# A change to a kernel

A Trainium2 kernel in raw Bass. Each change is traced through the code before it is run; then its result is given, and at the end why.

## The inputs

From the reference program:

~~~python
kernel_name = 'mk_conv_preact_d4_conv_nhwc32_r2_df3bb2'
~~~

The reference program's inputs, by name, type and shape:

~~~text
x: float32 [32, 32, 32, 32]
L0_conv_weight: float32 [1, 32, 32, 32, 32, 9]
L0_conv_bias_p: float32 [1, 32, 32, 32]
L0_conv_gamma: float32 [32]
L0_conv_beta: float32 [32]
L1_conv_weights: float32 [32, 32, 32, 32, 3, 3]
L2_conv_weight: float32 [1, 32, 32, 32, 32, 9]
L2_conv_bias_p: float32 [1, 32, 32, 32]
L2_conv_gamma: float32 [32]
L2_conv_beta: float32 [32]
L3_conv_weight: float32 [32, 32, 560, 32]
L3_conv_idx_a: int32 [496]
L3_conv_idx_b: int32 [496]
~~~

## The kernel

This version passes the check below. Parts that the changes do not touch are left out, as marked.

~~~python
from contextlib import ExitStack
import concourse.bass as bass
from concourse import mybir
F32 = mybir.dt.float32
F16 = mybir.dt.float16
BF16 = mybir.dt.bfloat16
I32 = mybir.dt.int32
ALU = mybir.AluOpType
ACT = mybir.ActivationFunctionType
X = mybir.AxisListType.X
P = 128
B = C = H = W = 32
G = 4
V = 32 // G
U = 32
ROW = V * B
STATE = U * ROW
TAPS = 3
KC = TAPS * C
CHUNK = V * G * TAPS * C
PAD = U + 2
UC = 2
RING = 4
ACT_ABS = 640
NCHUNK = 8
CU = U // NCHUNK
GN_COUNT = C * H * 2
BN_COUNT = B * H * W
GN_EPS = 1e-5
BN_EPS = 1e-5
HALF_SCALE = 1024.0
PAIRS = W * (W - 1) // 2
FEATS = 2 * W + PAIRS
PT = 4
TILED = PT * P
SQUARES = TILED - PAIRS
REST = W - SQUARES
C4 = 4
NK = V * C // C4
POS = G * C4
FCOL = POS * B
PART = C * B
KPART = C // C4
GROUP = 4
NGROUP = NK // GROUP
WSLOTS = 6
WSTEP = PT * POS * W
OWN = C * W
FSLOTS = 6
LSLOTS = 3
TILES = NK * PT
SIGNS_AFTER = (5, 7)
WEIGHTS_AFTER = (1, 6, 7)
ROWS_AFTER = 5
X_PIECES = 5
MASKS = 2
def build(nc, x, w_conv, bias, gamma_beta, w_pairs, w_own, w_square, mats, sel_rows, sel_index, out):
    ctx = ExitStack()
    with ctx:
        def sb(name, shape, dt):
            return ctx.enter_context(nc.sbuf_tensor(name, shape, dt))
        def sem(name):
            return ctx.enter_context(nc.semaphore(name))
        def sems(name, n):
            return [sem(f"{name}{i}") for i in range(n)]
        state_a = sb("state_a", [P, STATE], F32)
        state_b = sb("state_b", [P, STATE], F32)
        work = sb("work", [P, 2 * STATE], F32)
        norm = work[:, 0:STATE]
        norm16 = norm.bitcast(F16)
        WIN = UC * PAD * B
        window = [work[0:KC, STATE + n * WIN:STATE + (n + 1) * WIN] for n in range(2)]
        SPARE = STATE + 2 * WIN
# ... lines 74 to 78 left out
        wring = sb("wring", [P, RING, CHUNK], F32)
        signs = sb("signs", [P, 2, CHUNK], F16)
# ... lines 81 to 86 left out
        mean, rstd, tmp_a, tmp_b = (stats[:, n, :] for n in range(2, 6))
        PAIR = ROW // 2
# ... lines 89 to 94 left out
        row_sums = sb("row_sums", [P, U * V], F32)
# ... lines 96 to 98 left out
        relu_sums = sb("relu_sums", [P, NCHUNK], F32)
        sel = sb("sel", [P, TILED], F16)
        row_id = sb("row_id", [P, 1], F32)
        xn = work[:, 0:2 * PART].rearrange("p (s n) -> p s n", s=2)
        xsq = work[:, 2 * PART:4 * PART].rearrange("p (s n) -> p s n", s=2)
        parts = work[:, 4 * PART:8 * PART].bitcast(F16).rearrange("p (s g n) -> p s g n", s=2, g=G)
        own_w = work[:, STATE:STATE + 4 * OWN].rearrange("p (s k n) -> p s k n", s=2, k=2)
        hi_lo = signs.rearrange("p s n -> p (s n)")[:, 0:4 * PART].rearrange("p (s k n) -> p s k n", s=2, k=2)
        wpairs = wring.rearrange("p s n -> p (s n)")[:, 0:WSLOTS * WSTEP].rearrange("p (s n) -> p s n", s=WSLOTS)
        feats = state_b[:, 0:FSLOTS * FCOL].rearrange("p (s n) -> p s n", s=FSLOTS)
        left = state_b[:, FSLOTS * FCOL:(FSLOTS + LSLOTS) * FCOL].rearrange("p (s n) -> p s n", s=LSLOTS)
        psum = ctx.enter_context(nc.psum_tensor("psum", [P, 8, 512], F32))
        image = nc.dram_tensor("image", (C, PAD, PAD, B), I32, kind="Internal").ap()
        x_in = sems("x_in", NCHUNK)
        consts_in = sem("consts_in")
# ... lines 114 to 118 left out
        signs_made = sem("signs_made")
        sums_cleared = sem("sums_cleared")
        abs_made = sem("abs_made")
# ... lines 122 to 129 left out
        xn_made = sems("xn_made", 4)
# ... lines 131 to 153 left out
        centred = sem("centred")
        hi_split = sem("hi_split")
        lo_split = sem("lo_split")
        squared = sem("squared")
        parts_in = sems("parts_in", 2)
        pairs_in = sems("pairs_in", WSLOTS)
        own_zeroed = sem("own_zeroed")
        own_in = sems("own_in", 2)
        own_used = sem("own_used")
        gathered = sem("gathered")
        left_made = sem("left_made")
        feats_made = sem("feats_made")
        mixed = sem("mixed")
        result_made = sem("result_made")
        out_sem = sem("out_sem")
        block = ctx.enter_context(nc.Block())
        states = [(state_a, state_b), (state_a, state_b), (state_b, state_a)]
        def rows(t, c):
            return t[:, c * CU * ROW:(c + 1) * CU * ROW]
        @block.sync
        def _(sp):
            def load_weights(layer, u, slot):
                sp.dma_start(wring[0:KC, slot, :], w_conv[layer][u]).then_inc(w_in[slot], 16)
            def load_pairs(k):
                sp.dma_start(wpairs[:, k % WSLOTS, :], w_pairs[k]).then_inc(pairs_in[k % WSLOTS], 16)
            def load_own(i):
                sp.dma_start(own_w[:, i % 2, 0, :], w_own[i]).then_inc(own_in[i % 2], 16)
                for g in range(G):
                    sp.dma_start(own_w[g * W + SQUARES:(g + 1) * W, i % 2, 1, :], w_square[i, g]).then_inc(own_in[i % 2], 16)
            def load_rows(n, u, taps=range(1, TAPS)):
                for tap in taps:
                    sp.dma_start(window[n][tap * C:(tap + 1) * C, :].bitcast(I32),
                                 image[:, bass.ds(u + tap, UC), :, :].rearrange("c u v b -> c (u v b)")
                                 ).then_inc(window_in[n], 16)
            for c in range(NCHUNK):
                sp.dma_start(rows(state_a, c), rows(x, c)).then_inc(x_in[c], 16)
            sp.dma_start(mats_sb[:, :, :], mats).then_inc(mats_in, 16)
            for s in range(RING):
# ... lines 192 to 199 left out
            for layer in range(3):
# ... lines 201 to 205 left out
                def slot_used(u):
                    if layer == 1:
                        sp.wait_ge(conv_done, U * layer + u + 1)
                    else:
                        sp.wait_ge(signs_made, U * (layer // 2) + u + 1)
                        sp.wait_ge(abs_made, U * (layer // 2) + u + 1)
                def next_weights(u, s):
                    slot_used(u)
                    load_weights(layer, u + RING, s)
                def next_rows(u, it, s):
                    sp.wait_ge(tile_free[s // 2], it + ((U // UC // 2 - 1) * layer + 1))
                    load_rows(s // 2, u + 1 + UC)
# ... lines 218 to 245 left out
                for s in range(RING):
# ... lines 247 to 249 left out
                    else:
                        for k in range(WSLOTS):
                            if (WSTEP * (k + 1) - 1) // CHUNK == s:
                                load_pairs(k)
            sp.wait_ge(own_zeroed, 1)
            for i in range(2):
                load_own(i)
            for k in range(NK):
                sp.wait_ge(mixed, PT * (k + 1))
                if k + WSLOTS < NK:
                    load_pairs(k + WSLOTS)
                if k % KPART == 1 and 2 <= k // KPART + 1 < V:
                    sp.wait_ge(own_used, k // KPART * (KPART // GROUP))
                    load_own(k // KPART + 1)
                if k % GROUP == 1 and k > GROUP:
                    sp.wait_ge(result_made, k // GROUP)
                    cols = slice((k // GROUP - 1) * GROUP * C4 * B, k // GROUP * GROUP * C4 * B)
                    sp.dma_start(out[:, cols], state_a[:, cols]).then_inc(out_sem, 16)
            sp.wait_ge(result_made, NGROUP)
            cols = slice((NGROUP - 1) * GROUP * C4 * B, NGROUP * GROUP * C4 * B)
            sp.dma_start(out[:, cols], state_a[:, cols]).then_inc(out_sem, 16)
            sp.wait_ge(out_sem, 16 * NGROUP)
        @block.gpsimd
        def _(pool):
            pool.memset(zeros, 0.0).then_inc(zeros_set, 1)
            for n, (dst, src) in enumerate([(gb_sb[:, :], gamma_beta),
                                            (bias_sb[0][:, :], bias[0]), (bias_sb[1][:, :], bias[1]),
                                            (sel_i, sel_index), (row_id[:, :], sel_rows)]):
                pool.dma_start(dst, src).then_inc(consts_in, 16)
            tiles = U // UC // 2
            def copy_rows(n, other_done, reload=True):
                pool.wait_ge(window_in[1 - n], other_done)
                if reload:
                    pool.tensor_tensor(spare, zeros[0:1, 0:1], zeros[0:1, 0:1], ALU.add).then_inc(tile_free[n], 1)
                pool.tensor_copy(window[n][0:C, :], window[1 - n][(TAPS - 1) * C:KC, :]).then_inc(window_in[n], 16)
            for layer in range(3):
                copy_rows(1, 16 * TAPS * (tiles * layer + 1), reload=False)
                with pool.Fori(0, tiles - 1) as it:
                    for n in range(2):
                        pool.wait_ge(conv_done, it * RING + (U * layer + UC * (n + 1)))
                        copy_rows(n, it * (16 * TAPS) + 16 * TAPS * (tiles * layer + 1 + n))
            pool.wait_ge(conv_done, 3 * U)
            for n in range(2):
                last = pool.memset(own_w[:, n, 1, :], 0.0)
            last.then_inc(own_zeroed, 1)
            def spread(i):
                pool.wait_ge(hi_split, i + 1)
                pool.wait_ge(lo_split, i + 1)
                if i >= 2:
                    pool.wait_ge(gathered, (i - 1) * KPART * PT)
                for k in range(2):
                    for g in range(G):
                        for side in range(2):
                            first = (2 * side + k) * W
                            pool.dma_start(parts[first:first + W, i % 2, g, :],
                                           hi_lo[g * W:(g + 1) * W, i % 2, k, :]).then_inc(parts_in[i % 2], 16)
            m_op, r_op = (t[:, 0:B].unsqueeze(1).to_broadcast([P, C, B]) for t in (mean, rstd))
            spread(0)
            for i in range(1, V):
                if i >= 2:
                    pool.wait_ge(own_used, (i - 1) * (KPART // GROUP))
                    pool.wait_ge(squared, i - 1)
                    pool.wait_ge(hi_split, i - 1)
                    pool.wait_ge(lo_split, i - 1)
                dst, src = (t.rearrange("p (c b) -> p c b", b=B) for t in (xn[:, i % 2, :], state_a[:, i * PART:(i + 1) * PART]))
                pool.tensor_tensor(dst, src, m_op, ALU.subtract).then_inc(centred, 1)
                pool.wait_ge(centred, i)
                pool.tensor_tensor(dst, dst, r_op, ALU.mult).then_inc(xn_made[3], 1)
                spread(i)
        CONSTS = 16 * 5
        @block.scalar
        def _(act):
            chain = [0]
            def link(ins):
                chain[0] += 1
                ins.then_inc(act_chain, 1)
            def square(layer):
                st, scratch = states[layer]
                for c in range(NCHUNK):
                    if layer == 0:
                        act.wait_ge(x_in[c], 16)
                    else:
                        act.wait_ge(state_done[0], c + 1)
                    act.activation(rows(scratch, c), rows(st, c), ACT.Square).then_inc(squares[layer], 1)
            def take_root(out, inv, nth):
                act.wait_ge(inverse, nth)
                act.activation(out, inv, ACT.Sqrt).then_inc(root, 1)
            def signs_of(s):
                act.activation(signs[0:KC, s % 2, :], wring[0:KC, s, :], ACT.Sign).then_inc(signs_made, 1)
            def magnitudes(m, u, col, s, width):
                act.wait_ge(signs_made, u + U * m)
                return act.activation(unused[:, 0:width], wring[0:KC, s, CHUNK - width:CHUNK], ACT.Abs,
                                      accum_out=abs_sums[0:KC, col])
            def all_magnitudes(m, u):
                if u or m:
                    act.wait_ge(abs_made, U * m + u)
                act.activation(unused, wring[0:KC, u, :], ACT.Abs,
                               accum_out=abs_sums[0:KC, u:u + 1]).then_inc(abs_made, 1)
            for layer in range(3):
                st, scratch = states[layer]
# ... lines 350 to 366 left out
                    def square_u(u, s):
                        act.wait_ge(bank_free, u + (RING + U * layer + 1))
                        act.activation(u_squared[s], scratch[:, bass.ds(u * ROW, ROW)],
                                       ACT.Square).then_inc(u_row_squared, 1)
# ... lines 371 to 380 left out
                for c in range(NCHUNK):
                    act.wait_ge(xn_made[layer], c + 1)
                    us = slice(c * CU, (c + 1) * CU)
                    act.activation(hi[:, us], t[:, us], ACT.Copy).then_inc(hi_made[layer], 1)
                    if c < RING - 1:
                        act.wait_ge(w_in[c + 1], 16 * (8 * layer + 1))
                        all_magnitudes(m, c + 1)
                    if c in SIGNS_AFTER:
                        u = 2 + SIGNS_AFTER.index(c)
                        act.wait_ge(conv_done, U * layer + u - 1)
                        signs_of(u)
                def square_row(u, col):
                    if m or not isinstance(u, int) or u:
                        act.wait_ge(rows_squared, u + U * m)
                    act.wait_ge(bank_free, u + (RING + U * layer + 1))
                    act.activation(tmp_b[:, 0:ROW], scratch[:, bass.ds(u * ROW, ROW)], ACT.Square,
                                   accum_out=square_sums[:, col]).then_inc(rows_squared, 1)
                for u in range(RING - 2):
                    square_row(u, slice(u, u + 1))
# ... lines 400 to 416 left out
            for i in range(V):
                act.wait_ge(transposed, i + 1)
                act.activation(norm[:, i * 1024:(i + 1) * 1024], state_a[:, i * 1024:(i + 1) * 1024],
                               ACT.Square).then_inc(squares[3], 1)
            take_root(rstd[:, 0:B], tmp_a[:, 0:B], 6)
            def high_and_square(i):
                act.wait_ge(xn_made[3], i + 1)
                if i >= 2:
                    act.wait_ge(parts_in[i % 2], 16 * 4 * G * (i // 2))
                act.activation(hi_lo[:, i % 2, 0, :], xn[:, i % 2, :], ACT.Copy, scale=HALF_SCALE).then_inc(hi_split, 1)
                if i >= 2:
                    act.wait_ge(own_used, (i - 1) * (KPART // GROUP))
                act.activation(xsq[:, i % 2, :], xn[:, i % 2, :], ACT.Square).then_inc(squared, 1)
            high_and_square(0)
            for n in range(TILES):
                if n % (KPART * PT) == KPART * PT // 4 and n // (KPART * PT) + 1 < V:
                    high_and_square(n // (KPART * PT) + 1)
                act.wait_ge(gathered, n + 1)
                if n >= LSLOTS:
                    act.wait_ge(feats_made, n - LSLOTS + 1)
                act.activation(left[:, n % LSLOTS, :], psum[:, 2 * (n % 3), :], ACT.Copy,
                               scale=1.0 / HALF_SCALE / HALF_SCALE).then_inc(left_made, 1)
        @block.vector
        def _(dve):
            chain = [0]
            def link(ins):
                chain[0] += 1
                ins.then_inc(dve_chain, 1)
                dve.wait_ge(dve_chain, chain[0])
            def inverse_root(out, var, tmp, eps, nth):
                link(dve.tensor_scalar(var, var, eps, None, ALU.add))
                dve.reciprocal(tmp, var).then_inc(inverse, 1)
                dve.wait_ge(root, nth)
                link(dve.tensor_tensor(tmp, out, out, ALU.mult))
                link(dve.tensor_tensor(tmp, tmp, var, ALU.mult))
                link(dve.tensor_scalar(tmp, tmp, -0.5, 1.5, ALU.mult, ALU.add))
                link(dve.tensor_tensor(out, out, tmp, ALU.mult))
            dve.memset(sc[:, :], 0.0).then_inc(bank_free, RING)
            dve.memset(abs_sums[:, :], 0.0).then_inc(sums_cleared, 1)
            def pairs_of_v(t):
                return t.rearrange("p (u r) -> p r u", r=ROW)
            def pairs_of_u(t):
                return t.rearrange("p (u k b) -> p u b k", u=U // 2, b=B)
            for layer in range(3):
                st, scratch = states[layer]
                by_v = layer < 2
                if by_v:
                    half = U // 2 * ROW
                    if layer == 0:
                        for c in range(X_PIECES):
                            dve.wait_ge(x_in[c], 16)
                        dve.tensor_reduce(x_front, pairs_of_v(st[:, 0:X_PIECES * CU * ROW]), X, ALU.add).then_inc(gn_red[0], 1)
                    for h in range(2):
                        dve.wait_ge(squares[layer], NCHUNK // 2 * (h + 1))
# ... lines 471 to 473 left out
                    dve.wait_ge(gn_acc[layer], 1)
                    dve.tensor_copy(red[:, 0, 0:ROW], psum[:, 4, 0:ROW]).then_inc(gn_red[layer], 1)
                dve.wait_ge(gn_sums[layer], 1)
                if by_v:
                    def each(t):
                        return t[:, 0:PAIR].rearrange("p (q b) -> p q b", b=B)
                    def both(t):
                        return t[:, 0:ROW].rearrange("p (q t b) -> p q t b", t=2, b=B)
# ... lines 482 to 552 left out
                def evacuate(u, s):
                    dve.wait_ge(conv_done, u + (U * layer + 1))
                    raw = scratch[:, bass.ds(u * ROW, ROW)].rearrange("p (v b) -> p v b", b=B)
                    dve.tensor_reduce(raw, psum[:, s, :].rearrange("p (v k b) -> p v b k", k=2, b=B), X,
                                      ALU.add).then_inc(bank_free, 1)
                    dve.wait_ge(bank_free, u + (RING + U * layer + 1))
                    dve.tensor_reduce(row_sums[:, bass.ds(u * V, V)], raw, X, ALU.add).then_inc(rows_summed, 1)
# ... lines 560 to 595 left out
                for c in range(NCHUNK):
                    y = rows(scratch, c).rearrange("p (r b) -> p r b", b=B)
                    off = offset[:, c * CU * V:(c + 1) * CU * V].unsqueeze(2).to_broadcast([P, CU * V, B])
                    dve.scalar_tensor_tensor(y, y, sc[:, 25:26], off, ALU.mult, ALU.add).then_inc(bn_affine[m], 1)
                for c in range(MASKS):
                    dve.wait_ge(relu_made[m], c + 1)
                    dve.tensor_scalar(rows(scratch, c), rows(scratch, c), 0.0, None, ALU.is_gt).then_inc(masked[m], 1)
                dve.wait_ge(relu_made[m], NCHUNK)
                dve.tensor_reduce(sc[:, 13:14], relu_sums[:, :], X, ALU.add).then_inc(relu_red[m], 1)
                dve.wait_ge(relu_total[m], 1)
                link(dve.tensor_scalar(sc[:, 14:15], psum[:, 4, 24:25], 1.0 / (BN_COUNT * C), None, ALU.mult))
                for c in range(NCHUNK):
# ... lines 608 to 611 left out
                    dve.scalar_tensor_tensor(rows(st, c), rows(scratch, c), sc[:, 14:15], rows(st, c),
                                             ALU.mult, ALU.add).then_inc(state_done[layer], 1)
            dve.wait_ge(state_done[2], NCHUNK)
            old = state_b[:, :].rearrange("p (w i b) -> p i b w", w=W, b=B)
# ... lines 616 to 620 left out
            dve.tensor_reduce(red[:, 1, 0:B], norm.rearrange("p (r b) -> p b r", b=B), X,
                              ALU.add).then_inc(gn_red[3], 1)
            dve.wait_ge(gn_acc[3], 1)
            link(dve.tensor_reduce(red[:, 0, 0:B], psum[:, 4, :].rearrange("p (c b) -> p b c", b=B), X, ALU.add))
# ... lines 625 to 632 left out
            link(dve.tensor_tensor(first, old, m_op, ALU.subtract))
            dve.tensor_tensor(first, first, r_op, ALU.mult).then_inc(xn_made[3], 1)
            def low(i):
                dve.wait_ge(xn_made[3], i + 1)
                dve.wait_ge(hi_split, i + 1)
                dve.scalar_tensor_tensor(hi_lo[:, i % 2, 1, :], xn[:, i % 2, :], HALF_SCALE, hi_lo[:, i % 2, 0, :],
                                         ALU.mult, ALU.subtract).then_inc(lo_split, 1)
            def add_result(grp):
                dve.wait_ge(mixed, (grp + 1) * GROUP * PT)
                cols = slice(grp * GROUP * C4 * B, (grp + 1) * GROUP * C4 * B)
                dve.tensor_tensor(state_a[:, cols], psum[:, 6 + grp % 2, :], state_a[:, cols], ALU.add
                                  ).then_inc(result_made, 1)
            low(0)
            for n in range(TILES):
                if n % (KPART * PT) == KPART * PT // 4 + 2 and n // (KPART * PT) + 1 < V:
                    low(n // (KPART * PT) + 1)
                if n % (GROUP * PT) == PT and n > PT:
                    add_result(n // (GROUP * PT) - 1)
                dve.wait_ge(left_made, n + 1)
                if n >= FSLOTS:
                    dve.wait_ge(mixed, n - FSLOTS + 1)
                dve.tensor_tensor(feats[:, n % FSLOTS, :], psum[:, 2 * (n % 3) + 1, :], left[:, n % LSLOTS, :],
                                  ALU.mult).then_inc(feats_made, 1)
            add_result(NGROUP - 1)
        @block.tensor
        def _(pe):
            pe.wait_ge(mats_in, 16)
            for layer in range(3):
                st, scratch = states[layer]
                by_v = layer < 2
                if by_v:
# ... lines 664 to 672 left out
                    if layer == 0:
                        pe.wait_ge(gn_red[0], 1)
                        last = pe.matmul(psum[:, 4, 0:ROW], in_quadrant, x_front, start=False, stop=True)
                    last.then_inc(gn_acc[layer], 1)
                    pe.wait_ge(gn_red[layer], 4 if layer == 0 else 3)
                    for side in range(2):
                        views = [red[:, side, h * ROW:(h + 1) * ROW].rearrange("p (q t b) -> p q t b", t=2, b=B)[:, :, t, :]
# ... lines 680 to 683 left out
                else:
                    early = U // 2 - 2
                    for pairs, need in ((slice(0, early), 2 * early), (slice(early, U // 2), U)):
                        pe.wait_ge(u_row_summed, need)
                        for side in range(2):
                            for t in range(2):
                                r = (u_sums, u_squares)[side].rearrange("p (u t b) -> p u t b", t=2, b=B)[:, pairs, t, :]
                                last = pe.matmul(psum[:, 5 + side, pairs.start * B:pairs.stop * B], everywhere, r,
                                                 start=(t == 0), stop=(t == 1))
                last.then_inc(gn_sums[layer], 1)
                binary = layer != 1
                cols = 2 * B if binary else B
                with pe.Fori(0, U // RING) as it:
                    for s in range(RING):
                        if s % UC == 0:
                            pe.wait_ge(window_in[s // UC], it * (16 * TAPS) + 16 * TAPS * (8 * layer + 1))
                        if binary:
                            pe.wait_ge(signs_made, it * RING + (U * (layer // 2) + s + 1))
                            wt = signs[0:KC, s % 2, :]
                        else:
# ... lines 704 to 717 left out
                        else:
                            wt = wt.rearrange("p (v t m) -> p v t m", v=V, t=TAPS)
                            pe.wait_ge(bank_free, it * RING + (RING + U * layer + s - 1))
                            for v in range(V):
                                for t in range(TAPS):
                                    bank = s % 2 * 2 + v // (V // 2)
                                    col = v % (V // 2) * G * cols
                                    last = pe.matmul(psum[:, bank, col:col + G * cols], wt[:, v, t, :],
# ... lines 726 to 728 left out
                                                     skip_group_check=True)
                        last.then_inc(conv_done, 1)
                if not binary:
                    continue
                m = layer // 2
                pe.wait_ge(abs_red[m], 1)
                pe.matmul(psum[:, 4, 0:1], everywhere[0:KC, :], abs_sum[0:KC, :], start=True, stop=True).then_inc(abs_total[m], 1)
                pe.wait_ge(bn_sums_in[m], 1)
                pe.matmul(psum[:, 4, 8:10], same_channel, sc[:, 2:4], start=True, stop=True).then_inc(bn_sums[m], 1)
                pe.wait_ge(relu_red[m], 1)
                pe.matmul(psum[:, 4, 24:25], everywhere, sc[:, 13:14], start=True, stop=True).then_inc(relu_total[m], 1)
            for i in range(V):
                pe.wait_ge(transposed, i + 1)
                for h in range(2):
                    last = pe.matmul(psum[:, 4, :], same_pair, state_a[:, (2 * i + h) * 512:(2 * i + h + 1) * 512],
                                     start=(i == 0 and h == 0), stop=(i == V - 1 and h == 1))
            last.then_inc(gn_acc[3], 1)
            pe.wait_ge(gn_red[3], 1)
            pe.matmul(psum[:, 5, 0:B], same_pair, red[:, 1, 0:B], start=True, stop=True).then_inc(gn_sums[3], 1)
            pe.wait_ge(sel_made, 1)
            def gather(n):
                i, cq = n // PT // KPART, n // PT % KPART
                if n % (KPART * PT) == 0:
                    pe.wait_ge(parts_in[i % 2], 16 * 4 * G * (i // 2 + 1))
                if n >= 3:
                    pe.wait_ge(feats_made, n - 2)
                t = n % PT
                for side in range(2):
                    half = slice(side * 2 * W, (side + 1) * 2 * W)
                    last = pe.matmul(psum[:, 2 * (n % 3) + side, :], sel[half, t * P:(t + 1) * P],
                                     parts[half, i % 2, :, cq * C4 * B:(cq + 1) * C4 * B], start=True, stop=True)
                last.then_inc(gathered, 1)
            def own_terms(grp):
                i, first = grp // (KPART // GROUP), grp % (KPART // GROUP) * GROUP * C4
                if grp >= 2:
                    pe.wait_ge(result_made, grp - 1)
                if first == 0:
                    pe.wait_ge(own_in[i % 2], 16 * (1 + G) * (i // 2 + 1))
                    pe.wait_ge(squared, i + 1)
                for k in range(2):
                    for c in range(first, first + GROUP * C4):
                        for g in range(G):
                            q = slice(g * W, (g + 1) * W)
                            last = pe.matmul(psum[q, 6 + grp % 2, (c - first) * B:(c - first + 1) * B],
                                             own_w[q, i % 2, k, c * W:(c + 1) * W], (xn, xsq)[k][q, i % 2, c * B:(c + 1) * B],
                                             start=(k == 0 and c == first), stop=False, skip_group_check=True)
                last.then_inc(own_used, 1)
            def mix(n):
                k, t = n // PT, n % PT
                grp, s = k // GROUP, k % GROUP
                if t == 0:
                    pe.wait_ge(pairs_in[k % WSLOTS], 16 * (k // WSLOTS + 1))
                pe.wait_ge(feats_made, n + 1)
                wt = wpairs[:, k % WSLOTS, :].rearrange("p (t c g o) -> p t c g o", t=PT, c=C4, g=G)
                f = feats[:, n % FSLOTS, :].rearrange("p (g c b) -> p g c b", g=G, c=C4)
                for c in range(C4):
                    for g in range(G):
                        col = (s * C4 + c) * B
                        last = pe.matmul(psum[g * W:(g + 1) * W, 6 + grp % 2, col:col + B], wt[:, t, c, g, :], f[:, g, c, :],
                                         start=False, stop=(s == GROUP - 1 and t == PT - 1), skip_group_check=True)
                last.then_inc(mixed, 1)
            for n in range(2):
                gather(n)
            for n in range(0, TILES, 2):
                if n % (GROUP * PT) == 0:
                    own_terms(n // (GROUP * PT))
                for m in range(n + 2, min(n + 4, TILES)):
                    gather(m)
                for m in range(n, n + 2):
                    mix(m)
def _rearranged(np, inputs):
    x = inputs["x"]
    xs = x.reshape(B, C, H, G, V).transpose(3, 1, 2, 4, 0).reshape(P, STATE)
    w0 = inputs["L0_conv_weight"].reshape(C, C, H, G, V, TAPS, TAPS)
    w0 = w0.transpose(2, 5, 1, 4, 3, 6, 0).reshape(U, KC, CHUNK)
    w1 = inputs["L1_conv_weights"].reshape(G, V, W, C, C, TAPS, TAPS)
    w1 = w1.transpose(2, 5, 4, 1, 6, 0, 3).reshape(U, KC, CHUNK)
    w2 = inputs["L2_conv_weight"].reshape(C, C, G, V, W, TAPS, TAPS)
    w2 = w2.transpose(4, 6, 1, 3, 2, 5, 0).reshape(U, KC, CHUNK)
    b0 = inputs["L0_conv_bias_p"].reshape(C, H, G, V).transpose(2, 0, 1, 3).reshape(P, U * V)
    b2 = inputs["L2_conv_bias_p"].reshape(C, G, V, W).transpose(1, 0, 3, 2).reshape(P, U * V)
    gb = np.stack([np.tile(inputs[n], G) for n in
                   ("L0_conv_gamma", "L0_conv_beta", "L2_conv_gamma", "L2_conv_beta")], axis=1)
    w3 = inputs["L3_conv_weight"].reshape(C // C4, C4, G, V, FEATS, W)
    tiled = np.concatenate([w3[..., 2 * W:, :], w3[..., W:W + SQUARES, :]], axis=4).reshape(C // C4, C4, G, V, PT, P, W)
    pairs3 = tiled.transpose(3, 0, 5, 4, 1, 2, 6).reshape(NK, P, WSTEP)
    w3 = w3.reshape(C, G, V, FEATS, W)
    own3 = w3[..., :W, :].transpose(2, 1, 3, 0, 4).reshape(V, P, OWN)
    square3 = w3[..., W + SQUARES:2 * W, :].transpose(2, 1, 3, 0, 4).reshape(V, G, REST, OWN)
    p = np.arange(P)
    mats = np.stack([p[:, None] // C == p // C, np.ones((P, P), bool), p[:, None] % C == p % C,
                     p[:, None] % C // 2 == p % C // 2], axis=1).astype(np.float32)
    own = np.arange(SQUARES, dtype=np.int32)
    sides = [np.concatenate([inputs[n].astype(np.int32), own]) for n in ("L3_conv_idx_a", "L3_conv_idx_b")]
    index = np.repeat(np.stack(sides), 2 * W, axis=0)
    row = (np.arange(P) % W).astype(np.float32)[:, None]
    return {"x": xs, "w0": w0, "w1": w1, "w2": w2, "b0": b0, "b2": b2, "gb": gb, "pairs3": pairs3, "own3": own3,
            "square3": square3, "mats": mats, "row": row, "index": index}
def kernel(**inputs):
# ... lines 828 to 833 left out
    a = {k: nc.dram_tensor(f"in_{k}", v.shape, mybir.dt.from_np(v.dtype), kind="ExternalInput").ap()
         for k, v in arrays.items()}
    out = nc.dram_tensor("out_0", (P, STATE), F32, kind="ExternalOutput").ap()
# ... lines 837 to 842 left out
~~~

## The check

Each version is built for the chip and then run in the instruction-level simulator with its race detector on. The run must end, and the outputs must be finite and agree with the reference within bounds. A version can fail by a data race, a semaphore race, a deadlock, NaN or inf, wrong values, a read of memory that it has not written, or a refusal by the build. The simulator fills memory that was never written with NaN and refuses most reads of bytes that still belong to an earlier tile.

## Change 1, to the kernel above

~~~diff
--- before.py
+++ after.py
@@ -43,10 +43,15 @@
 KPART = C // C4
 GROUP = 4
 NGROUP = NK // GROUP
-WSLOTS = 6
+WSLOTS = 4
 WSTEP = PT * POS * W
-OWN = C * W
-FSLOTS = 6
+HALF = GROUP // 2
+GT = GROUP * PT
+GCOLS = GROUP * C4 * B
+OWN = GROUP * C4 * W
+ASLOTS = 2
+BSLOTS = 4
+FSLOTS = 8
 LSLOTS = 3
 TILES = NK * PT
 SIGNS_AFTER = (5, 7)
@@ -99,14 +104,18 @@
         relu_sums = sb("relu_sums", [P, NCHUNK], F32)
         sel = sb("sel", [P, TILED], F16)
         row_id = sb("row_id", [P, 1], F32)
-        xn = work[:, 0:2 * PART].rearrange("p (s n) -> p s n", s=2)
-        xsq = work[:, 2 * PART:4 * PART].rearrange("p (s n) -> p s n", s=2)
-        parts = work[:, 4 * PART:8 * PART].bitcast(F16).rearrange("p (s g n) -> p s g n", s=2, g=G)
-        own_w = work[:, STATE:STATE + 4 * OWN].rearrange("p (s k n) -> p s k n", s=2, k=2)
+        parts = work.bitcast(F16).rearrange("p (g n) -> p g n", g=G)
+        WEND = WSLOTS * WSTEP
+        beside = wring.rearrange("p s n -> p (s n)")[:, WEND:WEND + 2 * OWN + 2 * GCOLS]
+        own_w = beside[:, 0:2 * OWN].rearrange("p (k n) -> p k n", k=2)
+        own_x, own_xsq = (beside[:, 2 * OWN + k * GCOLS:2 * OWN + (k + 1) * GCOLS] for k in range(2))
         hi_lo = signs.rearrange("p s n -> p (s n)")[:, 0:4 * PART].rearrange("p (s k n) -> p s k n", s=2, k=2)
+        ring = signs.rearrange("p s n -> p (s n)")[:, 4 * PART:4 * PART + GROUP * FCOL].rearrange("p (s n) -> p s n", s=GROUP)
         wpairs = wring.rearrange("p s n -> p (s n)")[:, 0:WSLOTS * WSTEP].rearrange("p (s n) -> p s n", s=WSLOTS)
         feats = state_b[:, 0:FSLOTS * FCOL].rearrange("p (s n) -> p s n", s=FSLOTS)
         left = state_b[:, FSLOTS * FCOL:(FSLOTS + LSLOTS) * FCOL].rearrange("p (s n) -> p s n", s=LSLOTS)
+        BESIDE = (FSLOTS + LSLOTS) * FCOL
+        xn = state_b[:, BESIDE:BESIDE + 2 * PART].rearrange("p (s n) -> p s n", s=2)
         psum = ctx.enter_context(nc.psum_tensor("psum", [P, 8, 512], F32))
         image = nc.dram_tensor("image", (C, PAD, PAD, B), I32, kind="Internal").ap()
         x_in = sems("x_in", NCHUNK)
@@ -155,10 +164,12 @@
         hi_split = sem("hi_split")
         lo_split = sem("lo_split")
         squared = sem("squared")
-        parts_in = sems("parts_in", 2)
+        parts_in = sems("parts_in", V)
         pairs_in = sems("pairs_in", WSLOTS)
         own_zeroed = sem("own_zeroed")
-        own_in = sems("own_in", 2)
+        own_in = sem("own_in")
+        own_copied = sem("own_copied")
+        ring_made = sem("ring_made")
         own_used = sem("own_used")
         gathered = sem("gathered")
         left_made = sem("left_made")
@@ -176,10 +187,10 @@
                 sp.dma_start(wring[0:KC, slot, :], w_conv[layer][u]).then_inc(w_in[slot], 16)
             def load_pairs(k):
                 sp.dma_start(wpairs[:, k % WSLOTS, :], w_pairs[k]).then_inc(pairs_in[k % WSLOTS], 16)
-            def load_own(i):
-                sp.dma_start(own_w[:, i % 2, 0, :], w_own[i]).then_inc(own_in[i % 2], 16)
+            def load_own(grp):
+                sp.dma_start(own_w[:, 0, :], w_own[grp]).then_inc(own_in, 16)
                 for g in range(G):
-                    sp.dma_start(own_w[g * W + SQUARES:(g + 1) * W, i % 2, 1, :], w_square[i, g]).then_inc(own_in[i % 2], 16)
+                    sp.dma_start(own_w[g * W + SQUARES:(g + 1) * W, 1, :], w_square[grp, g]).then_inc(own_in, 16)
             def load_rows(n, u, taps=range(1, TAPS)):
                 for tap in taps:
                     sp.dma_start(window[n][tap * C:(tap + 1) * C, :].bitcast(I32),
@@ -252,23 +263,37 @@
                             if (WSTEP * (k + 1) - 1) // CHUNK == s:
                                 load_pairs(k)
             sp.wait_ge(own_zeroed, 1)
+            load_own(0)
+            def spread(i):
+                sp.wait_ge(hi_split, i + 1)
+                sp.wait_ge(lo_split, i + 1)
+                for k in range(2):
+                    for g in range(G):
+                        for side in range(2):
+                            first = (2 * side + k) * W
+                            sp.dma_start(parts[first:first + W, g, i * PART:(i + 1) * PART],
+                                         hi_lo[g * W:(g + 1) * W, i % 2, k, :]).then_inc(parts_in[i], 16)
             for i in range(2):
-                load_own(i)
+                spread(i)
             for k in range(NK):
                 sp.wait_ge(mixed, PT * (k + 1))
                 if k + WSLOTS < NK:
                     load_pairs(k + WSLOTS)
-                if k % KPART == 1 and 2 <= k // KPART + 1 < V:
-                    sp.wait_ge(own_used, k // KPART * (KPART // GROUP))
-                    load_own(k // KPART + 1)
-                if k % GROUP == 1 and k > GROUP:
-                    sp.wait_ge(result_made, k // GROUP)
-                    cols = slice((k // GROUP - 1) * GROUP * C4 * B, k // GROUP * GROUP * C4 * B)
+                grp, half = k // GROUP, k % GROUP // HALF
+                if k % GROUP == 1 and grp + 1 < NGROUP:
+                    sp.wait_ge(own_used, 2 * (grp + 1))
+                    load_own(grp + 1)
+                if k % (2 * GROUP) == 2 * GROUP - 1 and (grp + 3) // 2 < V:
+                    spread((grp + 3) // 2)
+                if k % HALF == 1 and k > HALF:
+                    done = k // HALF
+                    sp.wait_ge(result_made, 2 + done)
+                    cols = slice((done - 1) * HALF * C4 * B, done * HALF * C4 * B)
                     sp.dma_start(out[:, cols], state_a[:, cols]).then_inc(out_sem, 16)
-            sp.wait_ge(result_made, NGROUP)
-            cols = slice((NGROUP - 1) * GROUP * C4 * B, NGROUP * GROUP * C4 * B)
+            sp.wait_ge(result_made, 2 + 2 * NGROUP)
+            cols = slice((2 * NGROUP - 1) * HALF * C4 * B, 2 * NGROUP * HALF * C4 * B)
             sp.dma_start(out[:, cols], state_a[:, cols]).then_inc(out_sem, 16)
-            sp.wait_ge(out_sem, 16 * NGROUP)
+            sp.wait_ge(out_sem, 16 * 2 * NGROUP)
         @block.gpsimd
         def _(pool):
             pool.memset(zeros, 0.0).then_inc(zeros_set, 1)
@@ -289,33 +314,41 @@
                         pool.wait_ge(conv_done, it * RING + (U * layer + UC * (n + 1)))
                         copy_rows(n, it * (16 * TAPS) + 16 * TAPS * (tiles * layer + 1 + n))
             pool.wait_ge(conv_done, 3 * U)
-            for n in range(2):
-                last = pool.memset(own_w[:, n, 1, :], 0.0)
-            last.then_inc(own_zeroed, 1)
-            def spread(i):
-                pool.wait_ge(hi_split, i + 1)
-                pool.wait_ge(lo_split, i + 1)
+            pool.wait_ge(signs_made, 2 * U)
+            pool.wait_ge(abs_made, 2 * U)
+            pool.memset(own_w[:, 1, :], 0.0).then_inc(own_zeroed, 1)
+            def copy_ring(k):
+                if k % (2 * GROUP) == 0:
+                    pool.wait_ge(parts_in[k // GROUP // 2], 16 * 4 * G)
+                if k >= GROUP:
+                    pool.wait_ge(gathered, (k - GROUP + 1) * PT)
+                pool.tensor_copy(ring[:, k % GROUP, :].rearrange("p (g n) -> p g n", g=G),
+                                 parts[:, :, k * C4 * B:(k + 1) * C4 * B]).then_inc(ring_made, 1)
+            def copy_own(grp):
+                pool.wait_ge(xn_made[3], grp // 2 + 1)
+                if grp:
+                    pool.wait_ge(own_used, 2 * grp)
+                pool.tensor_copy(own_x, xn[:, grp // 2 % 2, grp % 2 * GCOLS:(grp % 2 + 1) * GCOLS]).then_inc(own_copied, 1)
+            m_op, r_op = (t[:, 0:B].unsqueeze(1).to_broadcast([P, C, B]) for t in (mean, rstd))
+            def normalise(i):
                 if i >= 2:
-                    pool.wait_ge(gathered, (i - 1) * KPART * PT)
-                for k in range(2):
-                    for g in range(G):
-                        for side in range(2):
-                            first = (2 * side + k) * W
-                            pool.dma_start(parts[first:first + W, i % 2, g, :],
-                                           hi_lo[g * W:(g + 1) * W, i % 2, k, :]).then_inc(parts_in[i % 2], 16)
-            m_op, r_op = (t[:, 0:B].unsqueeze(1).to_broadcast([P, C, B]) for t in (mean, rstd))
-            spread(0)
-            for i in range(1, V):
-                if i >= 2:
-                    pool.wait_ge(own_used, (i - 1) * (KPART // GROUP))
-                    pool.wait_ge(squared, i - 1)
+                    pool.wait_ge(squared, 2 * (i - 1))
                     pool.wait_ge(hi_split, i - 1)
                     pool.wait_ge(lo_split, i - 1)
+                    pool.wait_ge(own_copied, 2 * (i - 1))
                 dst, src = (t.rearrange("p (c b) -> p c b", b=B) for t in (xn[:, i % 2, :], state_a[:, i * PART:(i + 1) * PART]))
                 pool.tensor_tensor(dst, src, m_op, ALU.subtract).then_inc(centred, 1)
                 pool.wait_ge(centred, i)
                 pool.tensor_tensor(dst, dst, r_op, ALU.mult).then_inc(xn_made[3], 1)
-                spread(i)
+            normalise(1)
+            for grp in range(NGROUP):
+                copy_ring(grp * GROUP)
+                copy_ring(grp * GROUP + 1)
+                copy_own(grp)
+                if grp % 2 and grp // 2 + 2 < V:
+                    normalise(grp // 2 + 2)
+                copy_ring(grp * GROUP + 2)
+                copy_ring(grp * GROUP + 3)
         CONSTS = 16 * 5
         @block.scalar
         def _(act):
@@ -419,22 +452,31 @@
                 act.activation(norm[:, i * 1024:(i + 1) * 1024], state_a[:, i * 1024:(i + 1) * 1024],
                                ACT.Square).then_inc(squares[3], 1)
             take_root(rstd[:, 0:B], tmp_a[:, 0:B], 6)
-            def high_and_square(i):
+            def high(i):
                 act.wait_ge(xn_made[3], i + 1)
                 if i >= 2:
-                    act.wait_ge(parts_in[i % 2], 16 * 4 * G * (i // 2))
+                    act.wait_ge(parts_in[i - 2], 16 * 4 * G)
                 act.activation(hi_lo[:, i % 2, 0, :], xn[:, i % 2, :], ACT.Copy, scale=HALF_SCALE).then_inc(hi_split, 1)
-                if i >= 2:
-                    act.wait_ge(own_used, (i - 1) * (KPART // GROUP))
-                act.activation(xsq[:, i % 2, :], xn[:, i % 2, :], ACT.Square).then_inc(squared, 1)
-            high_and_square(0)
+            def square_own(grp):
+                act.wait_ge(xn_made[3], grp // 2 + 1)
+                if grp:
+                    act.wait_ge(own_used, 2 * grp)
+                act.activation(own_xsq, xn[:, grp // 2 % 2, grp % 2 * GCOLS:(grp % 2 + 1) * GCOLS],
+                               ACT.Square).then_inc(squared, 1)
+            high(0)
+            act.wait_ge(own_zeroed, 1)
+            square_own(0)
+            high(1)
             for n in range(TILES):
-                if n % (KPART * PT) == KPART * PT // 4 and n // (KPART * PT) + 1 < V:
-                    high_and_square(n // (KPART * PT) + 1)
+                grp, t = n // GT, n % GT
+                if t == GT // 2 and grp + 1 < NGROUP:
+                    square_own(grp + 1)
+                if t == GT // 2 + 4 and grp % 2 and grp // 2 + 2 < V:
+                    high(grp // 2 + 2)
                 act.wait_ge(gathered, n + 1)
                 if n >= LSLOTS:
                     act.wait_ge(feats_made, n - LSLOTS + 1)
-                act.activation(left[:, n % LSLOTS, :], psum[:, 2 * (n % 3), :], ACT.Copy,
+                act.activation(left[:, n % LSLOTS, :], psum[:, n % ASLOTS, :], ACT.Copy,
                                scale=1.0 / HALF_SCALE / HALF_SCALE).then_inc(left_made, 1)
         @block.vector
         def _(dve):
@@ -453,6 +495,7 @@
                 link(dve.tensor_tensor(out, out, tmp, ALU.mult))
             dve.memset(sc[:, :], 0.0).then_inc(bank_free, RING)
             dve.memset(abs_sums[:, :], 0.0).then_inc(sums_cleared, 1)
+            dve.memset(row_sums[:, 0:1], 0.0).then_inc(result_made, 2)
             def pairs_of_v(t):
                 return t.rearrange("p (u r) -> p r u", r=ROW)
             def pairs_of_u(t):
@@ -637,23 +680,25 @@
                 dve.wait_ge(hi_split, i + 1)
                 dve.scalar_tensor_tensor(hi_lo[:, i % 2, 1, :], xn[:, i % 2, :], HALF_SCALE, hi_lo[:, i % 2, 0, :],
                                          ALU.mult, ALU.subtract).then_inc(lo_split, 1)
-            def add_result(grp):
-                dve.wait_ge(mixed, (grp + 1) * GROUP * PT)
-                cols = slice(grp * GROUP * C4 * B, (grp + 1) * GROUP * C4 * B)
-                dve.tensor_tensor(state_a[:, cols], psum[:, 6 + grp % 2, :], state_a[:, cols], ALU.add
+            def add_result(half):
+                dve.wait_ge(mixed, (half + 1) * HALF * PT)
+                cols = slice(half * HALF * C4 * B, (half + 1) * HALF * C4 * B)
+                dve.tensor_tensor(state_a[:, cols], psum[:, 6 + half % 2, 0:HALF * C4 * B], state_a[:, cols], ALU.add
                                   ).then_inc(result_made, 1)
             low(0)
+            low(1)
             for n in range(TILES):
-                if n % (KPART * PT) == KPART * PT // 4 + 2 and n // (KPART * PT) + 1 < V:
-                    low(n // (KPART * PT) + 1)
-                if n % (GROUP * PT) == PT and n > PT:
-                    add_result(n // (GROUP * PT) - 1)
+                grp, t = n // GT, n % GT
+                if t == GT // 2 + 6 and grp % 2 and grp // 2 + 2 < V:
+                    low(grp // 2 + 2)
+                if n % (HALF * PT) == 3 and n > HALF * PT:
+                    add_result(n // (HALF * PT) - 1)
                 dve.wait_ge(left_made, n + 1)
                 if n >= FSLOTS:
                     dve.wait_ge(mixed, n - FSLOTS + 1)
-                dve.tensor_tensor(feats[:, n % FSLOTS, :], psum[:, 2 * (n % 3) + 1, :], left[:, n % LSLOTS, :],
+                dve.tensor_tensor(feats[:, n % FSLOTS, :], psum[:, ASLOTS + n % BSLOTS, :], left[:, n % LSLOTS, :],
                                   ALU.mult).then_inc(feats_made, 1)
-            add_result(NGROUP - 1)
+            add_result(2 * NGROUP - 1)
         @block.tensor
         def _(pe):
             pe.wait_ge(mats_in, 16)
@@ -746,56 +791,62 @@
             pe.wait_ge(gn_red[3], 1)
             pe.matmul(psum[:, 5, 0:B], same_pair, red[:, 1, 0:B], start=True, stop=True).then_inc(gn_sums[3], 1)
             pe.wait_ge(sel_made, 1)
-            def gather(n):
-                i, cq = n // PT // KPART, n // PT % KPART
-                if n % (KPART * PT) == 0:
-                    pe.wait_ge(parts_in[i % 2], 16 * 4 * G * (i // 2 + 1))
-                if n >= 3:
-                    pe.wait_ge(feats_made, n - 2)
-                t = n % PT
+            def gather(j, t):
+                if t % PT == 0:
+                    pe.wait_ge(ring_made, j * GROUP + (t // PT + 1))
                 for side in range(2):
                     half = slice(side * 2 * W, (side + 1) * 2 * W)
-                    last = pe.matmul(psum[:, 2 * (n % 3) + side, :], sel[half, t * P:(t + 1) * P],
-                                     parts[half, i % 2, :, cq * C4 * B:(cq + 1) * C4 * B], start=True, stop=True)
+                    bank = (0, ASLOTS)[side] + t % (ASLOTS, BSLOTS)[side]
+                    last = pe.matmul(psum[:, bank, :], sel[half, t % PT * P:(t % PT + 1) * P],
+                                     ring[half, t // PT, :], start=True, stop=True)
                 last.then_inc(gathered, 1)
-            def own_terms(grp):
-                i, first = grp // (KPART // GROUP), grp % (KPART // GROUP) * GROUP * C4
-                if grp >= 2:
-                    pe.wait_ge(result_made, grp - 1)
-                if first == 0:
-                    pe.wait_ge(own_in[i % 2], 16 * (1 + G) * (i // 2 + 1))
-                    pe.wait_ge(squared, i + 1)
+            def own_terms(j, half):
+                pe.wait_ge(result_made, j * 2 + (half + 1))
+                if half == 0:
+                    pe.wait_ge(own_in, j * (16 * (1 + G)) + 16 * (1 + G))
+                    pe.wait_ge(own_copied, j + 1)
+                    pe.wait_ge(squared, j + 1)
                 for k in range(2):
-                    for c in range(first, first + GROUP * C4):
+                    for c in range(HALF * C4):
+                        n = half * HALF * C4 + c
                         for g in range(G):
                             q = slice(g * W, (g + 1) * W)
-                            last = pe.matmul(psum[q, 6 + grp % 2, (c - first) * B:(c - first + 1) * B],
-                                             own_w[q, i % 2, k, c * W:(c + 1) * W], (xn, xsq)[k][q, i % 2, c * B:(c + 1) * B],
-                                             start=(k == 0 and c == first), stop=False, skip_group_check=True)
+                            last = pe.matmul(psum[q, 6 + half, c * B:(c + 1) * B], own_w[q, k, n * W:(n + 1) * W],
+                                             (own_x, own_xsq)[k][q, n * B:(n + 1) * B],
+                                             start=(k == 0 and c == 0), stop=False, skip_group_check=True)
                 last.then_inc(own_used, 1)
-            def mix(n):
-                k, t = n // PT, n % PT
-                grp, s = k // GROUP, k % GROUP
-                if t == 0:
-                    pe.wait_ge(pairs_in[k % WSLOTS], 16 * (k // WSLOTS + 1))
-                pe.wait_ge(feats_made, n + 1)
-                wt = wpairs[:, k % WSLOTS, :].rearrange("p (t c g o) -> p t c g o", t=PT, c=C4, g=G)
-                f = feats[:, n % FSLOTS, :].rearrange("p (g c b) -> p g c b", g=G, c=C4)
+            def mix(j, t):
+                s = t // PT
+                if t % PT == 0:
+                    pe.wait_ge(pairs_in[s], j * 16 + 16)
+                pe.wait_ge(feats_made, j * GT + (t + 1))
+                wt = wpairs[:, s, :].rearrange("p (t c g o) -> p t c g o", t=PT, c=C4, g=G)
+                f = feats[:, t % FSLOTS, :].rearrange("p (g c b) -> p g c b", g=G, c=C4)
                 for c in range(C4):
                     for g in range(G):
-                        col = (s * C4 + c) * B
-                        last = pe.matmul(psum[g * W:(g + 1) * W, 6 + grp % 2, col:col + B], wt[:, t, c, g, :], f[:, g, c, :],
-                                         start=False, stop=(s == GROUP - 1 and t == PT - 1), skip_group_check=True)
+                        col = (s % HALF * C4 + c) * B
+                        last = pe.matmul(psum[g * W:(g + 1) * W, 6 + s // HALF, col:col + B], wt[:, t % PT, c, g, :],
+                                         f[:, g, c, :], start=False, stop=(t % (HALF * PT) == HALF * PT - 1),
+                                         skip_group_check=True)
                 last.then_inc(mixed, 1)
-            for n in range(2):
-                gather(n)
-            for n in range(0, TILES, 2):
-                if n % (GROUP * PT) == 0:
-                    own_terms(n // (GROUP * PT))
-                for m in range(n + 2, min(n + 4, TILES)):
-                    gather(m)
-                for m in range(n, n + 2):
-                    mix(m)
+            def group(j, ahead):
+                for t in range(GT):
+                    if t == 0:
+                        own_terms(j, 0)
+                    if t == GT // 2:
+                        own_terms(j, 1)
+                    if t + ASLOTS < GT or ahead:
+                        pe.wait_ge(left_made, j * GT + (t + 1))
+                        if t + ASLOTS < GT:
+                            gather(j, t + ASLOTS)
+                        else:
+                            gather(j + 1, t + ASLOTS - GT)
+                    mix(j, t)
+            for t in range(ASLOTS):
+                gather(0, t)
+            with pe.Fori(0, NGROUP - 1) as j:
+                group(j, True)
+            group(NGROUP - 1, False)
 def _rearranged(np, inputs):
     x = inputs["x"]
     xs = x.reshape(B, C, H, G, V).transpose(3, 1, 2, 4, 0).reshape(P, STATE)
@@ -812,9 +863,9 @@
     w3 = inputs["L3_conv_weight"].reshape(C // C4, C4, G, V, FEATS, W)
     tiled = np.concatenate([w3[..., 2 * W:, :], w3[..., W:W + SQUARES, :]], axis=4).reshape(C // C4, C4, G, V, PT, P, W)
     pairs3 = tiled.transpose(3, 0, 5, 4, 1, 2, 6).reshape(NK, P, WSTEP)
-    w3 = w3.reshape(C, G, V, FEATS, W)
-    own3 = w3[..., :W, :].transpose(2, 1, 3, 0, 4).reshape(V, P, OWN)
-    square3 = w3[..., W + SQUARES:2 * W, :].transpose(2, 1, 3, 0, 4).reshape(V, G, REST, OWN)
+    w3 = w3.reshape(C // C4 // GROUP, C4 * GROUP, G, V, FEATS, W)
+    own3 = w3[..., :W, :].transpose(3, 0, 2, 4, 1, 5).reshape(NGROUP, P, OWN)
+    square3 = w3[..., W + SQUARES:2 * W, :].transpose(3, 0, 2, 4, 1, 5).reshape(NGROUP, G, REST, OWN)
     p = np.arange(P)
     mats = np.stack([p[:, None] // C == p // C, np.ones((P, P), bool), p[:, None] % C == p % C,
                      p[:, None] % C // 2 == p % C // 2], axis=1).astype(np.float32)
~~~

### Trace

1. Hunks in order.
- Constants: WSLOTS 6→4, OWN 1024→512, FSLOTS 6→8, new HALF=2, GT=16, GCOLS=512, ASLOTS=2, BSLOTS=4.
- Views: `parts` spans all of `work`. `own_w`, `own_x`, `own_xsq` sit in `wring` behind the pair slots. `ring` sits in `signs`, and `xn` in `state_b`.
- Semaphores: `parts_in` ×8, single `own_in`, new `own_copied`, `ring_made`.
- SP: `load_own(grp)`, `spread` moves here from gpsimd, output goes by halves.
- gpsimd: two more waits, `copy_ring`, `copy_own`, `normalise`; `spread` removed.
- scalar: `high`, `square_own`, `left` from banks 0-1.
- vector: `result_made` +2, `low(1)` early, `add_result` by halves, pair side in banks 2-5.
- tensor: `gather`, `own_terms`, `mix` in a Fori over 15 groups plus one unrolled.
- Host: own and square weights per group.

2. Do the views fit? WEND = 4·2048 = 8192. Adding 2·512 + 2·512 gives 10240, within wring's 12288. `ring` covers signs elements 4096 to 6144, exactly 2·3072. feats and left end at 11·512 = 5632, and xn covers 5632 to 7680 of 8192. `parts` is 4·8192 f16 = 16384 f32, exactly `work`. All are in bounds. What else lives in `work` past SPARE stands in lines 74-78, which are left out.

3. Is the memset of `own_w[:, 1, :]` ordered with the convolution weights it overlays? It covers wring columns 8704 to 9216, inside ring slot 2. The readers are signs and magnitudes on scalar and, in layer 1, matmuls. `pool.wait_ge(conv_done, 3 * U)`, `signs_made` 64 and `abs_made` 64 cover them. SP waits for `own_zeroed` before `load_own(0)`, so that closes.

4. Next on gpsimd after the memset come only function definitions and the `m_op, r_op` view, then `normalise(1)`. For i = 1 the body skips `if i >= 2:` and issues `pool.tensor_tensor(dst, src, m_op, ALU.subtract)` at once. Who orders `m_op`, `r_op`, `src` and `dst`?

5. Before the change, `spread(0)` ran first, with `pool.wait_ge(hi_split, 1)` and `pool.wait_ge(lo_split, 1)`. `hi_split` 1 follows `xn_made[3]` 1, which vector raises after it has used mean and rstd. That was what held back the i = 1 pass. `spread` now belongs to SP, so those waits left the gpsimd stream. The remaining waits are conv_done 96, signs_made 64 and abs_made 64.

6. What is the machine doing at conv_done 96? The last layer-2 convolution matmul has finished. Its batch-norm tail has not: vector still evacuates the final rows, then waits for `bn_sums` work, runs `bn_affine` over `rows(scratch, c)` with scratch = state_a, and updates `rows(st, c)` with st = state_b, raising `state_done[2]`. Only afterwards does `old = state_b[...]` become the source for state_a, and `mean`/`rstd` get their layer-3 values through `gn_acc[3]`, `gn_sums[3]` and `take_root(rstd..., 6)`.

7. Numbers for `normalise(1)`: it reads state_a columns 1024 to 2048 and writes xn slot 1, state_b columns 6656 to 7680. `rows(..., c)` has width 4·256 = 1024. The read is chunk 1 of state_a, which vector rewrites in place in `scalar_tensor_tensor(y, y, ...)`. The write crosses chunks 6 and 7 of state_b, which vector reads and writes in the `state_done` pass. Do abs_made or signs_made 64 imply that pass is over? They count the weight work of layer 2 and precede the final matmuls and `abs_total`. They order nothing after the convolution.

8. Might a partial order come from elsewhere? `pool.wait_ge(centred, 1)` concerns its own first instruction. `copy_own(0)` does wait for `xn_made[3]`, but it stands later in the loop. PE's batch-norm matmuls depend on vector, not on gpsimd. The Trainium skill's overview says that engines have their own streams and meet only through semaphores, so vector's tail and this write are unordered. The old xn in `work` would not have overlaid state_b; the new placement makes even the destination live data. The finding stands on printed lines.

9. A second effect: `normalise(1)` raises `xn_made[3]`, and scalar's `high(0)` waits for 1 on it. Gpsimd's early increment can meet that wait instead of vector's. This is also a semaphore race, but its wait comes after the layer-3 squares and root, later than the overlap on state_a and state_b.

10. Remaining places. PSUM A side: `gather(j, t + 2)` reuses bank t%2 after `left_made` t+1. B side: bank 2 + t%4 for tile t+2 last held tile t-2, and mix(t-1) already waited for feats t. Closed.

11. Result counts: `own_terms(j, half)` for h = 2j+half waits h+1. The seed 2 plus the results of halves 0 to h-2 makes h+1. h = 0, 1 pass on the seed, and h = 31 waits 32. SP waits 2+done and ends at 34 = 2+32. Vector at n = 11 waits mixed 8, which needs feats 8, already issued. No cycle.

12. Own operands: own_in 80 per group, reload after own_used 2(grp+1); own_x and own_xsq wait for own_used 2·grp. `pairs_in[s]` at j·16+16 matches WSLOTS = GROUP. The ring copy for k ≥ 4 waits for gathered (k-3)·4, the tiles of k-4. `high(i)` waits for `parts_in[i-2]` 128 = 16·8, but `spread` issues 2·4·2 = 16 DMAs, a full count of 256.

13. Correction to step 12: `16 * 4 * G` is 16·4·4 = 256, which equals 16 DMAs of 16. It closes.

14. Forecast: the certain fault is the unguarded `normalise(1)`, which reads state_a, mean and rstd and overwrites state_b while vector's layer-2 tail still uses them. On every schedule nothing orders these accesses, and they come before the `xn_made[3]` ambiguity. Wrong values would follow, but the race detector should report a data race first.

Verdict before the run: it fails with a data race (chance of passing: 3 in 100).

### Result

The version failed with a data race.

~~~text
RaceCondition: Single-core race (core 0)
WRITE(state_a) without proper synchronization with prior op READ(state_a) which is Pool instruction #106, but this WRITE is only synchronized with Pool instructions through #104.
Prior Instruction I-1077 :  PL TensorTensor out=[dt.float32@state_b_set+6656:[[8192, 128], [1, 1024]]] in=[dt.float32@state_a_set+1024:[[8192, 128], [1, 1024]], dt.float32@stats_set+1024:[[3072, 128], [0, 32], [1, 32]]] op=AluOpType.subtract  update:S[centred]++1
Current Instruction I-4552 : DVE TensorScalarPtr out=[dt.float32@state_a_set+1024:[[8192, 128], [1, 1024]]] in=[dt.float32@state_a_set+1024:[[8192, 128], [1, 1024]], dt.float32@sc_set+25:[[32, 128], [1, 1]], dt.float32@stats_set+2592:[[3072, 128], [1, 32], [0, 32]]] op0=AluOpType.mult reverse0=False op1=AluOpType.add reverse1=False apply_transpose=False is_tensor_scalar_addr=False is_scalar_tensor_tensor=True is_tensor_tensor_scan=False negate_second_output=False  update:S[bn_affine1]++1
  Fil
~~~

## Trying a fix

Step 7 found it: Pool #106, `I-1077`, is the subtract of `normalise(1)` reading state_a+1024, and DVE `I-4552` is the `bn_affine` write of chunk 1. Pool must wait for vector's `xn_made[3]`, which follows layer 2's tail and the final mean and rstd.

~~~diff
--- before.py
+++ after.py
@@ -341,4 +341,5 @@
                 pool.wait_ge(centred, i)
                 pool.tensor_tensor(dst, dst, r_op, ALU.mult).then_inc(xn_made[3], 1)
+            pool.wait_ge(xn_made[3], 1)
             normalise(1)
             for grp in range(NGROUP):
~~~

Only vector can now raise `xn_made[3]` to 1, after its last use of the old state_b, so Pool's read, its write to xn slot 1 and its own increment all follow; step 9's ambiguity closes too. Vector reaches that increment without needing `normalise(1)`, so no cycle appears. The printed slot and count waits close. Lines left out may keep something else in `work` where `parts` now lies, which is the main risk. Chance of passing: 80 in 100.

The patched version passed the check.

The run confirms that the wait cures the fault; the patched version was not run on a chip. It gives up the illegal overlap of `normalise(1)` with vector's tail, and every part of the change stays. The forecast's "after its last use of the old state_b" rests partly on left-out lines, and so does its claim that no cycle appears; the pass bears out both for this run. No other printed place shows the same slip.

## Why change 1 failed

The check enforces this rule: where two engines touch the same bytes and at least one of them writes, semaphores must order the two accesses, directly or through a chain. Program order on one engine says nothing about the other. The Trainium skill's overview says the same of the engines.

In the passing kernel, gpsimd's `hi_split` 1 and `lo_split` 1 waits inside `spread(0)` protected the i = 1 pass.

A chip could give wrong results (not run): Pool could normalise unfinished values with old statistics and overwrite state_b before its residual update.

The trace in hindsight. The forecast was right. Steps 4 to 7 decided it: the removed `spread(0)` waits, the skipped `if i >= 2:` block and the column ranges.

Step 12 is false in "`parts_in[i-2]` 128 = 16·8": `16 * 4 * G` is 256, as step 13 then corrects. Step 10 names the wrong bank: tile t+2 goes to bank 2 + (t+2)%4, not 2 + t%4; that bank did last hold tile t-2, so its conclusion stands. Step 8 is misleading where it says that the new placement makes even the destination live: the old xn slot 1 was columns 1024 to 2048 of `norm`, which scalar writes in the layer-3 squares and vector then reduces, so an early pass would have hit live data there too. Step 7 says that `abs_made` 64 precedes the final matmuls, but no printed line orders it before them; the finding needs only that neither count waits for vector's tail.

The result settles the missing order on state_a. The semaphore race of step 9 follows from the code but was not reported; in the patched version Pool's increment comes after vector's, so that ambiguity is gone.

Step 2 left lines 74-78 open; the pass showed no fault from them. Step 6 rested partly on left-out lines for how `old` reaches state_a; the finding does not need them.

To carry over. When a block of instructions moves to another engine's queue, list the waits that leave with it and find which later instructions on the old queue relied on them. Check especially the first trips that skip a guarded wait such as `if i >= 2:`, and any destination moved onto live state.
